# A change to a kernel

A Trainium2 kernel in raw Bass. Each change is traced through the code before it is run; then its result is given, and at the end why.

## The inputs

From the reference program:

~~~python
kernel_name = 'mk_adaln_d1_jaxref_r4_9dfe2f'
~~~

The reference program's inputs, by name, type and shape:

~~~text
L0_attn_x: float32 [4, 512, 512]
L0_attn_wq_down: float32 [512, 192]
L0_attn_wq_up: float32 [192, 2048]
L0_attn_wq_rope: float32 [192, 1024]
L0_attn_wkv_down: float32 [512, 128]
L0_attn_wk_up: float32 [128, 2048]
L0_attn_wv_up: float32 [128, 2048]
L0_attn_wk_rope: float32 [512, 64]
L0_attn_wo: float32 [2048, 512]
L0_ffn_router_w: float32 [16, 512]
L0_ffn_w_gate: float32 [16, 512, 352]
L0_ffn_w_up: float32 [16, 512, 352]
L0_ffn_w_down: float32 [16, 352, 512]
L0_ffn_sh_gate: float32 [512, 1408]
L0_ffn_sh_up: float32 [512, 1408]
L0_ffn_sh_down: float32 [1408, 512]
L0_ffn_sh_gate_w: float32 [512, 1]
L0_c: float32 [4, 512]
L0_wmod: float32 [512, 3072]
~~~

## The kernel

This version passes the check below. Parts that the changes do not touch are left out, as marked.

~~~python
from contextlib import ExitStack
import concourse.bass as bass
from concourse import mybir
F32 = mybir.dt.float32
F32R = mybir.dt.float32r
BF16 = mybir.dt.bfloat16
U32 = mybir.dt.uint32
I32 = mybir.dt.int32
ALU = mybir.AluOpType
ACT = mybir.ActivationFunctionType
AX = mybir.AxisListType
P = 128
B, L, H = 4, 512, 512
NH, HD, RD = 16, 128, 64
QR, KVR = 192, 128
E, TOPK, IM, ISH = 16, 4, 352, 1408
N = B * L
KC = H // P
TT = L // P
NT = N // P
# ... lines 21 to 25 left out
HG = 4
NG = NH // HG
# ... lines 28 to 30 left out
RW = E + 1
TS = 256
TILES = N * TOPK // TS + E
CHUNKS = TILES * TS // P
IC = [(0, 128), (128, 128), (256, 96)]
NI = len(IC)
WIDTH = [max(256, (i + 1) * P) for i in range(TT)]
def r32(ap):
    return ap.bitcast(F32)
# ... lines 40 to 43 left out
def hold(eng, sem, value, passed):
    eng.wait_ge(sem, value)
    eng.sem_inc(passed, 1)
def setup_block(nc, t, d):
    with ExitStack() as ctx:
        def sb(name, shape, dt=F32):
            return ctx.enter_context(nc.sbuf_tensor(name, shape, dt))
        def sem(name):
            return ctx.enter_context(nc.semaphore(name))
# ... lines 53 to 72 left out
        ps = ctx.enter_context(nc.psum_tensor("ps_setup", [P, 8, 512], F32))
# ... lines 74 to 80 left out
        wo_loaded = [sem(f"wo_loaded{quarter}") for quarter in range(NG)]
# ... lines 82 to 110 left out
        def load_wo(sp, quarter):
            first = quarter * HG
            sp.dma_start(wo[:, first % (2 * HG):first % (2 * HG) + HG, :],
                         d["wo"].rearrange("(h p) n -> p h n", p=HD)[:, first:first + HG, :]).then_inc(
                wo_loaded[quarter], 16)
        @block.sync
        def _(sp):
# ... lines 118 to 127 left out
            for h in range(NH):
# ... lines 129 to 131 left out
                sp.dma_start(r32(d["head_w"][h]), r32(head_w[:, h % 2, :, :].rearrange("p s c -> p (s c)"))).then_inc(
# ... lines 133 to 136 left out
            for par in range(2):
                sp.wait_ge(head_stored[par], 16 * NH // 2)
# ... lines 139 to 157 left out
        def _(act):
# ... lines 159 to 171 left out
            for dst, src, at, width in pieces:
                act.dma_start(down_raw[:, :, dst:dst + width], src[:, :, at:at + width]).then_inc(down_loaded, 16)
            act.dma_start(rw_row[0:E, :], d["router_w"]).then_inc(router_loaded, 16)
            act.dma_start(rw_row[E:RW, :], d["sh_gate_w"].rearrange("n a -> a n")).then_inc(router_loaded, 16)
            for name in ("rope_q", "rope_kc", "rope_ks"):
                act.dma_start(t[name][:, :], d[name]).then_inc(tables_loaded, 16)
            for h in range(NH):
# ... lines 179 to 182 left out
                nc.scalar.activation(head_w[:, h % 2, 2, :], ps[:, M_PS[h % 2], P:2 * P], ACT.Copy).then_inc(m_hi, 1)
                act.wait_ge(o_mm, h + 1)
                nc.scalar.activation(t["wo_hi"][:, h, :], ps[:, O_PS[h % 2], :], ACT.Copy).then_inc(o_hi, 1)
# ... lines 186 to 193 left out
        def turn(pe, h):
            if h % (NH // 2) == 0:
                pe.wait_ge(up_loaded[h // (NH // 2)], 64)
            if h >= 2:
                pe.wait_ge(turned_copied, h - 1)
            cols = slice(h * HD, (h + 1) * HD)
            bank = T_PS[h % 2]
            ident = t["ident"]
            nc.tensor.transpose(ps[:, bank, 0:P], wq_up[:, cols], ident[:, :])
            nc.tensor.transpose(ps[:, bank, P:P + QX], wq_up1[:, cols], ident[0:QX, 0:QX])
            nc.tensor.transpose(ps[:, bank, P + QX:2 * P], wq_up1[:, cols], ident[0:QX, 0:QX])
            nc.tensor.transpose(ps[:, bank, 2 * P:3 * P], wk_up[:, cols], ident[:, :])
            nc.tensor.transpose(ps[:, bank, 3 * P:4 * P], wv_up[:, cols], ident[:, :]).then_inc(turned, 1)
        @block.tensor
        def _(pe):
# ... lines 209 to 215 left out
            for h in range(NH):
# ... lines 217 to 226 left out
                if h % HG == 0:
                    pe.wait_ge(wo_loaded[h // HG], 16)
# ... lines 229 to 253 left out
        def split_products(dve, h):
            dve.wait_ge(m_hi, h + 1)
            nc.vector.tensor_tensor(head_w[:, h % 2, 1, :], ps[:, M_PS[h % 2], 0:P], r32(head_w[:, h % 2, 0, :]),
                                    ALU.subtract).then_inc(m_lo, 1)
            nc.vector.tensor_tensor(head_w[QX:P, h % 2, 2, :], ps[QX:P, M_PS[h % 2], P:2 * P],
                                    r32(head_w[QX:P, h % 2, 2, :]), ALU.subtract).then_inc(m_lo, 1)
            dve.wait_ge(rope_hi, h + 1)
            for half in range(2):
                out = slice(half * RD, (half + 1) * RD)
                nc.vector.tensor_tensor(head_w[QX:P, h % 2, 5, out], wqr1[QX:P, h * RD:(h + 1) * RD],
                                        r32(head_w[QX:P, h % 2, 5, out]), ALU.subtract).then_inc(rope1_lo, 1)
            dve.wait_ge(o_hi, h + 1)
            nc.vector.tensor_tensor(t["wo_lo"][:, h, :], ps[:, O_PS[h % 2], :], r32(t["wo_hi"][:, h, :]),
                                    ALU.subtract).then_inc(o_lo, 1)
        def take_mod(dve, j):
# ... lines 269 to 281 left out
            nc.vector.scalar_tensor_tensor(gate_abs[:, :], gate_row[:, :], -1.0, gate_row[:, :],
                                           ALU.mult, ALU.max).then_inc(gate_step, 1)
            nc.vector.tensor_scalar(gate_sgn[:, :], gate_row[:, :], 0.0, 2.0, ALU.is_ge,
                                    ALU.mult).then_inc(gate_step, 1)
# ... lines 286 to 288 left out
            nc.vector.scalar_tensor_tensor(mod_rows[:, half, :], gate_sgn[:, :], -1.0, gate_abs[:, :],
                                           ALU.add, ALU.mult).then_inc(gates_ready, 1)
        @block.vector
        def _(dve):
# ... lines 293 to 296 left out
            nc.vector.reciprocal(c_silu[:, :], c_silu[:, :]).then_inc(c_step, 1)
            dve.wait_ge(c_step, 2)
            nc.vector.tensor_tensor(c_silu[:, :], c_row[:, :], c_silu[:, :], ALU.mult).then_inc(c_step, 1)
# ... lines 300 to 305 left out
            for h in range(NH):
# ... lines 307 to 314 left out
                if h == NMOD + 1:
                    dve.wait_ge(router_mm, 1)
                    nc.vector.tensor_copy(t["router_T"][:, :, :].rearrange("p k e -> p (k e)"),
                                          ps[:, R_PS, 0:KC * RW]).then_inc(router_ready, 1)
# ... lines 319 to 322 left out
                if 2 <= h <= KC + 1:
                    dve.wait_ge(down_hi, h - 1)
                    nc.vector.tensor_tensor(t["down_lo"][:, h - 2, :], down_raw[:, h - 2, :],
                                            r32(t["down_hi"][:, h - 2, :]), ALU.subtract).then_inc(down_lo, 1)
            split_products(dve, NH - 1)
def attention_block(nc, t, d):
    with ExitStack() as ctx:
        def sb(name, shape, dt=F32):
            return ctx.enter_context(nc.sbuf_tensor(name, shape, dt))
        def sem(name):
# ... lines 333 to 347 stand in the diff
        q0_lo = sb("q0_lo", [P, L], F32R)
        q1_hi2 = sb("q1_hi2", [P, L], F32R)
        q1_lo = sb("q1_lo", [QX, L], F32R)
        kv_hi = sb("kv_hi", [P, L], F32R)
        kv_lo = sb("kv_lo", [P, L], F32R)
        kr_hi = sb("kr_hi", [P, L], F32R)
        kr_lo = sb("kr_lo", [P, L], F32R)
# ... lines 355 to 358 left out
        mod2 = r32(qc_hi[:, :, :])
        qc_lo = sb("qc_lo", [P, 2, L], F32R)
        qr_full = sb("qr_full", [P, L])
        qr_hi = sb("qr_hi", [P, 2, L], F32R)
        qr_lo = sb("qr_lo", [P, 2, L], F32R)
        mx = sb("mx", [P, 2, TT])
        nmx = sb("nmx", [P, 2, TT])
        sums = sb("sums", [P, 2, TT])
# ... lines 367 to 372 stand in the diff
        PROJ = [0, 1, 6, 7, 2]
        x_loaded = sem("x_loaded")
        ga_loaded = sem("ga_loaded")
        head_loaded = [sem(f"head_loaded{par}") for par in range(2)]
        x1_stored = sem("x1_stored")
        h2_stored = sem("h2_stored")
        mod_loaded = sem("mod_loaded")
        scaled_ready = sem("scaled_ready")
        rows_ready = sem("rows_ready")
        stats_ready = sem("stats_ready")
        mv_ready = sem("mv_ready")
# ... lines 384 to 390 stand in the diff
        h_hi_ready = sem("h_hi_ready")
        h_lo_ready = sem("h_lo_ready")
        proj_mm = sem("proj_mm")
        lat_hi = sem("lat_hi")
        lat_lo = sem("lat_lo")
        kv_full_ready = sem("kv_full_ready")
        kr_parts = sem("kr_parts")
# ... lines 398 to 400 left out
        zeros_ready = sem("zeros_ready")
        passed = {name: sem(f"passed_{name}") for name in ("sp", "pool", "dve", "act")}
        qr_mm = sem("qr_mm")
        qc_mm = sem("qc_mm")
        qr_full_ready = sem("qr_full_ready")
        qr_hi_ready = sem("qr_hi_ready")
        qr_lo_ready = sem("qr_lo_ready")
        qc_hi_ready = sem("qc_hi_ready")
        qc_lo_ready = sem("qc_lo_ready")
# ... lines 410 to 412 left out
        exp_done = sem("exp_done")
# ... lines 414 to 417 left out
        pt_lo_ready = sem("pt_lo_ready")
        ctx_mm = sem("ctx_mm")
        ctx_hi_ready = sem("ctx_hi_ready")
        ctx_lo_ready = sem("ctx_lo_ready")
        out_mm = sem("out_mm")
        gated_ready = sem("gated_ready")
# ... lines 424 to 430 stand in the diff
                for semaphore in seeded:
                    pool.sem_inc(semaphore, 1)
        def after(eng, semaphore, n):
            eng.wait_ge(semaphore, n + 1)
        block = ctx.enter_context(nc.Block())
        def steps(eng, b, step):
            step(b, 0, 0, first=True)
            with eng.Fori(0, NG - 1) as g:
# ... lines 439 to 445 stand in the diff
        def _(sp):
            def batch(b, last=False):
                hold(sp, gated_ready, 1 + b * (NG * TT), passed["sp"])
                sp.dma_start(ga_b[:, :], d["mod_rows"][bass.ds(b, 1), 0, :].to_broadcast([P, H])).then_inc(ga_loaded, 16)
                for h in range(2):
                    hold(sp, qc_mm, 1 + at_head(b, 0), passed["sp"])
                    sp.dma_start(r32(head_w[:, h, :, :].rearrange("p s c -> p (s c)")),
                                 r32(d["head_w"][h])).then_inc(head_loaded[h], 16)
                hold(sp, x1_stored, 1 + b * 16, passed["sp"])
                sp.dma_start(xt[:, :, :], d["x"][bass.ds(b, 1)].rearrange("a (t p) n -> p (a t) n", p=P)).then_inc(
                    x_loaded, 16)
                with sp.Fori(1, NH // 2) as pair:
                    for h in range(2):
                        hold(sp, qc_mm, 1 + at_head(b, pair * 2 + (h - 1)), passed["sp"])
# ... lines 460 to 469 stand in the diff
                                 ).then_inc(mod_loaded, 16)
                hold(sp, x_added, b * (NG * TT) + NG * TT, passed["sp"])
                sp.dma_start(d["x1"][bass.ds(b, 1)].rearrange("a (t p) n -> p (a t) n", p=P),
# ... lines 473 to 480 stand in the diff
            sp.dma_start(xn[:, :, :], d["x"][0].rearrange("(t p) n -> p t n", p=P)).then_inc(xn_loaded, 16)
            with sp.Fori(0, B - 1) as b:
# ... lines 483 to 504 stand in the diff
                    for tile in range(TT):
                        done = at_head(b, k) - HG + tile
# ... lines 507 to 539 stand in the diff
            def probs_high(b, k, i):
                done = at_head(b, k) * TT
                act.wait_ge(probs_T, done + (i + 1))
                if i == 0:
                    after(act, ctx_mm, at_head(b, k))
                nc.scalar.activation(pt_hi[:, 0:i + 1, i * P:(i + 1) * P],
                                     ps[:, PT, 0:(i + 1) * P].rearrange("p (k q) -> p k q", q=P),
                                     ACT.Copy).then_inc(pt_hi_ready, 1)
            def exps(b, k, par, i):
                act.wait_ge(nmx_ready, at_head(b, k) * TT + (i + 1))
# ... lines 550 to 556 stand in the diff
                    if not first:
                        probs_high(b, k - 1, i)
                    if not tail:
                        exps(b, k, j % 2, i)
                if not first:
                    after(act, ctx_mm, at_head(b, k))
# ... lines 563 to 572 stand in the diff
                act.wait_ge(v_T, b + 1)
# ... lines 574 to 592 stand in the diff
            def queries(b, k, par):
                n = at_head(b, k)
                pe.wait_ge(head_loaded[par], n * 8 + (16 - 8 * par))
                for bank, slot, mm, free in ((QRP, 3, qr_mm, qr_full_ready), (QC, 0, qc_mm, qc_lo_ready)):
# ... lines 597 to 603 left out
            def score(b, k, par, i, first):
                n = at_head(b, k)
                if i == 0:
                    after(pe, qc_lo_ready, n + 1)
                    after(pe, qr_lo_ready, n + 1)
                after(pe, exp_done, n * TT if first else n * TT + (i + 1 - TT))
# ... lines 610 to 626 left out
            def context(b, k):
# ... lines 628 to 632 left out
                for c in range(1, TT):
                    first_q = min(c, TT - 2) * P
                    three(nc, ps[:, CT, first_q:], v_hi[:, c, :], v_lo[:, c, :], pt_hi[:, c, first_q:],
                          pt_lo[:, c, first_q:], False, False)
                nc.tensor.matmul(ps[:, CT, :], v_lo[:, 0, :], pt_hi[:, 0, :], start=False,
                                 stop=True).then_inc(ctx_mm, 1)
            def project_out(b, k):
                n = at_head(b, k)
                after(pe, ctx_lo_ready, n)
                for tile in range(TT):
                    bank = PT + tile % 2
                    if tile >= 2:
                        after(pe, gated_ready, n - HG + (tile - 1))
                    for j in range(HG):
                        q = slice(tile * P, (tile + 1) * P)
                        head = bass.ds(k + (j - HG), 1) if not isinstance(k, int) else slice(k + j - HG, k + j - HG + 1)
                        w_hi, w_lo = (t[w][:, head, :].rearrange("p a n -> p (a n)") for w in ("wo_hi", "wo_lo"))
                        nc.tensor.matmul(ps[:, bank, :], ctx_hi[:, j, q], w_hi, start=(j == 0), stop=False)
                        nc.tensor.matmul(ps[:, bank, :], ctx_hi[:, j, q], w_lo, start=False, stop=False)
# ... lines 652 to 658 stand in the diff
                    if not first:
                        turn_probs(b, k - 1, (j - 1) % 2, i, after_out=(j == 1 and i == 0))
                    if not tail:
                        score(b, k, j % 2, i, first)
                if not first:
# ... lines 664 to 674 stand in the diff
                    cols = slice(m * P, (m + 1) * P)
                    for c in range(KC):
                        last = three(nc, ps[:, bank, :], t["down_hi"][:, c, cols], t["down_lo"][:, c, cols],
                                     h_hi[:, c, :], h_lo[:, c, :], c == 0, c == KC - 1)
# ... lines 679 to 742 stand in the diff
                n = at_head(b, k)
                dve.wait_ge(qr_mm, n + 1)
                after(dve, qr_lo_ready, n)
                nc.vector.tensor_tensor(qr_full[:, :], ps[:, QRP, :], t["rope_q"][:, :], ALU.mult).then_inc(
                    qr_full_ready, 1)
                after(dve, qr_full_ready, n + 1)
                nc.vector.tensor_copy(qr_hi[:, par, :], qr_full[:, :]).then_inc(qr_hi_ready, 1)
                dve.wait_ge(qc_hi_ready, n + 1)
                low(qc_lo[:, par, :], ps[:, QC, :], qc_hi[:, par, :], qc_lo_ready)
            def probs_low(b, k, i):
                dve.wait_ge(pt_hi_ready, at_head(b, k) * TT + (i + 1))
                out = (slice(None), slice(0, i + 1), slice(i * P, (i + 1) * P))
                low(pt_lo[out], ps[:, PT, 0:(i + 1) * P].rearrange("p (k q) -> p k q", q=P), pt_hi[out],
                    pt_lo_ready)
            def maxima(b, k, par, i):
                done = at_head(b, k) * TT
                dve.wait_ge(scores_mm, done + (i + 1))
                nc.vector.reduce_max(mx[:, par, i:i + 1], ps[:, S0 + i, 0:(i + 1) * P], AX.X).then_inc(mx_ready, 1)
                dve.wait_ge(mx_ready, done + (i + 1))
                nc.vector.tensor_scalar(nmx[:, par, i:i + 1], mx[:, par, i:i + 1], -SCALE, None,
                                        ALU.mult).then_inc(nmx_ready, 1)
            def normalize(b, k, par, i):
                done = at_head(b, k) * TT
                after(dve, exp_done, done + (i + 1))
                nc.vector.reciprocal(rsum[:, par, i:i + 1], sums[:, par, i:i + 1]).then_inc(rsum_ready, 1)
# ... lines 768 to 774 stand in the diff
                    if not first:
                        probs_low(b, k - 1, i)
                    if not tail:
                        maxima(b, k, j % 2, i)
                        if i > 0:
# ... lines 780 to 788 stand in the diff
                        after(dve, out_mm, done + 1)
                        if tile >= 2:
                            dve.wait_ge(x_added, done - 1)
                        nc.vector.tensor_tensor(gated[:, tile % 2, :], ps[:, PT + tile % 2, :], ga_b[:, :],
# ... lines 793 to 820 stand in the diff
                dve.wait_ge(ga_loaded, b * 16 + 16)
# ... lines 822 to 828 stand in the diff
            return outer.enter_context(nc.sbuf_tensor(name, shape, dt))
        t = {"logits": sb("logits", [P, NT, RW])}
        with ExitStack() as attn:
            def sa(name, shape, dt=F32):
                t[name] = attn.enter_context(nc.sbuf_tensor(name, shape, dt))
            sa("ident", [P, P])
            sa("eps", [P, 1])
# ... lines 836 to 838 left out
            sa("rope_kc", [P, L])
            sa("rope_ks", [P, L])
            sa("mod", [P, B, 2 * KC])
            sa("router_T", [P, KC, RW])
# ... lines 843 to 857 left out
        "before": np.tile(np.tril(np.ones((E, E), np.float32), -1).reshape(1, -1), (P, 1)),
# ... lines 859 to 869 left out
def route_block(nc, t, d):
    with ExitStack() as ctx:
        def sb(name, shape, dt=F32):
            return ctx.enter_context(nc.sbuf_tensor(name, shape, dt))
        def sem(name):
            return ctx.enter_context(nc.semaphore(name))
        expert_ids = sb("expert_ids", [P, E])
        before = sb("before", [P, E, E])
# ... lines 878 to 883 left out
        probs = sb("router_probs", [P, NT, E])
# ... lines 885 to 903 left out
        ps = ctx.enter_context(nc.psum_tensor("ps_route", [P, 2, 512], F32))
# ... lines 905 to 929 left out
        def _(act):
# ... lines 931 to 933 left out
            nc.scalar.activation(probs[:, :, :], probs[:, :, :], ACT.Exp).then_inc(exp_ready, 1)
# ... lines 935 to 942 left out
        def _(dve):
            done = [0]
            def step(ins):
                done[0] += 1
                ins.then_inc(step_done, 1)
                dve.wait_ge(step_done, done[0])
# ... lines 949 to 952 left out
            nc.vector.tensor_tensor(probs[:, :, :], logits, wide(top_logit[:, :]), ALU.subtract).then_inc(
# ... lines 954 to 976 left out
            nc.vector.tensor_tensor(member[:, :, :], member[:, :, :], chosen[:, 3, :, :], ALU.add).then_inc(
# ... lines 978 to 1012 left out
def shared_block(nc, t, d):
    with ExitStack() as ctx:
        def sb(name, shape, dt=F32):
            return ctx.enter_context(nc.sbuf_tensor(name, shape, dt))
        def sem(name):
            return ctx.enter_context(nc.semaphore(name))
        acc = t["acc"]
        h_hi = sb("h2_hi", [P, KC, N], F32R)
        h_lo = sb("h2_lo", [P, KC, N], F32R)
# ... lines 1022 to 1031 left out
        ps = ctx.enter_context(nc.psum_tensor("ps_shared", [P, 8, 512], F32))
# ... lines 1033 to 1047 left out
        def _(sp):
# ... lines 1049 to 1054 left out
            for part, name in ((h_hi, "h2_hi"), (h_lo, "h2_lo")):
                for b in range(B):
                    cols = slice(b * L, (b + 1) * L)
                    sp.dma_start(r32(part[:, :, cols]), r32(d[name][:, :, cols].rearrange("c p n -> p c n"))).then_inc(
# ... lines 1059 to 1062 left out
        def _(pool):
# ... lines 1064 to 1068 left out
            for s in range(NS):
# ... lines 1070 to 1076 left out
                nc.gpsimd.tensor_tensor(dn_lo[:, par, :, :], dn_raw[:, :, :], r32(dn_hi[:, par, :, :]),
                                        ALU.subtract).then_inc(w_lo_ready, 1)
                for tb in range(B):
                    for i, (_, rows) in enumerate(IC):
                        m = (s * B + tb) * NI + i
                        pool.wait_ge(act_hi_ready, m + 1)
                        nc.gpsimd.tensor_tensor(act_lo[0:rows, i, :], act_full[0:rows, m % 2, :],
                                                r32(act_hi[0:rows, i, :]), ALU.subtract).then_inc(act_lo_ready, 1)
# ... lines 1085 to 1088 left out
        def _(act):
            for m in range(NS * B * NI):
                i, (_, rows) = m % NI, IC[m % NI]
                act.wait_ge(up_mm, m + 1)
                nc.scalar.activation(silu[0:rows, m % 2, :], ps[0:rows, 2 * (m % 2), :], ACT.Silu).then_inc(
# ... lines 1094 to 1097 left out
                nc.scalar.activation(act_hi[0:rows, i, :], act_full[0:rows, m % 2, :], ACT.Copy).then_inc(
# ... lines 1099 to 1129 left out
        def _(dve):
            for s in range(NS):
# ... lines 1132 to 1139 left out
                for tb in range(B):
                    for i, (_, rows) in enumerate(IC):
# ... lines 1142 to 1145 left out
                        nc.vector.tensor_tensor(act_full[0:rows, m % 2, :], silu[0:rows, m % 2, :],
                                                ps[0:rows, 2 * (m % 2) + 1, :], ALU.mult).then_inc(act_full_ready, 1)
                    for i in range(TT):
                        tile = tb * TT + i
                        done = s * B * TT + tile
                        dve.wait_ge(down_mm, done + 1)
                        weight = t["shared_weight"][:, tile:tile + 1]
                        if s == 0:
                            nc.vector.tensor_scalar(acc[:, tile, :], ps[:, Y + i, :], weight, None,
                                                    ALU.mult).then_inc(y_added, 1)
                        else:
                            dve.wait_ge(y_added, done - B * TT + 1)
                            nc.vector.scalar_tensor_tensor(acc[:, tile, :], ps[:, Y + i, :], weight, acc[:, tile, :],
                                                           ALU.mult, ALU.add).then_inc(y_added, 1)
def routed_block(nc, t, d):
    with ExitStack() as ctx:
        def sb(name, shape, dt=F32):
            return ctx.enter_context(nc.sbuf_tensor(name, shape, dt))
        def sem(name):
            return ctx.enter_context(nc.semaphore(name))
# ... lines 1166 to 1171 left out
        h_hi = sb("h_tile_hi", [P, KC, TS], F32R)
        h_lo = sb("h_tile_lo", [P, KC, TS], F32R)
# ... lines 1174 to 1184 left out
        ps = ctx.enter_context(nc.psum_tensor("ps_routed", [P, 8, 512], F32))
# ... lines 1186 to 1197 left out
        h_hi_ready = sem("h_tile_hi_ready")
        h_lo_ready = sem("h_tile_lo_ready")
# ... lines 1200 to 1206 left out
        passed = {name: sem(f"passed2_{name}") for name in ("sp", "pool")}
        seeded = (gu_lo_ready, dn_lo_ready, turned, h_lo_ready, act_full_ready, act_lo_ready, down_mm,
                  y_ready, *y_stored)
        with nc.Block() as seeds:
            @seeds.gpsimd
            def _(pool):
                for semaphore in seeded:
                    pool.sem_inc(semaphore, 2)
        def after(eng, semaphore, n):
            eng.wait_ge(semaphore, n + 2)
        block = ctx.enter_context(nc.Block())
        def tiles(eng, body):
# ... lines 1219 to 1240 left out
        def _(pool):
            def gather(j, par):
# ... lines 1243 to 1248 left out
                for s in range(S):
                    nc.gpsimd.indirect_dma_start(
                        rows_in[:, par, s, :], None, d["h2_rows"],
                        bass.IndirectOffsetOnAxis(ap=index[:, par, 2 * s:2 * s + 1], axis=0)).then_inc(gathered[par], 16)
            def gu_low(j, par, c):
                pool.wait_ge(gu_hi_ready, j * KC + (c + 1))
                ins = nc.gpsimd.tensor_tensor(gu_lo[:, par, c, :], gu_raw[:, par, c, :], r32(gu_hi[:, par, c, :]),
# ... lines 1256 to 1258 left out
            def act_low(j, i):
                rows = IC[i][1]
# ... lines 1261 to 1311 left out
        def _(pe):
            def turn(j, par):
                pe.wait_ge(gathered[par], of_parity(j, par, 16 * S))
                after(pe, h_lo_ready, (j - 1) * 2 + 2)
                for c in range(KC):
                    for s in range(S):
                        at = (c % 2) * TS + s * P
                        last = nc.tensor.transpose(ps[:, T + c // 2, at:at + P],
                                                   rows_in[:, par, s, c * P:(c + 1) * P], ident[:, :])
                last.then_inc(turned, 1)
# ... lines 1322 to 1347 left out
        def _(dve):
# ... lines 1349 to 1357 left out
            def h_low(j):
                for half in range(2):
                    dve.wait_ge(h_hi_ready, j * 2 + (half + 1))
                    out = (slice(None), slice(2 * half, 2 * half + 2))
                    nc.vector.tensor_tensor(h_lo[out].rearrange("p c n -> p (c n)"), ps[:, T + half, :],
                                            r32(h_hi[out].rearrange("p c n -> p (c n)")),
                                            ALU.subtract).then_inc(h_lo_ready, 1)
            def activate(j, i):
                rows = IC[i][1]
# ... lines 1367 to 1394 left out
def combine_block(nc, t, d):
    with ExitStack() as ctx:
        def sb(name, shape, dt=F32):
            return ctx.enter_context(nc.sbuf_tensor(name, shape, dt))
        def sem(name):
            return ctx.enter_context(nc.semaphore(name))
# ... lines 1401 to 1410 left out
        def tokens(ap, b):
# ... lines 1412 to 1449 left out
        def sb(name, shape, dt=F32):
            t[name] = ctx.enter_context(nc.sbuf_tensor(name, shape, dt))
# ... lines 1452 to 1477 left out
def expert_layout(inputs):
    import numpy as np
    part = {k: np.asarray(inputs[f"L0_ffn_{k}"]) for k in ("w_gate", "w_up", "w_down", "sh_gate", "sh_up", "sh_down")}
# ... lines 1481 to 1503 left out
~~~

## The check

Each version is built for the chip and then run in the instruction-level simulator with its race detector on. The run must end, and the outputs must be finite and agree with the reference within bounds. A version can fail by a data race, a semaphore race, a deadlock, NaN or inf, wrong values, a read of memory that it has not written, or a refusal by the build. The simulator fills memory that was never written with NaN and refuses most reads of bytes that still belong to an earlier tile.

## Change 1, to the kernel above

~~~diff
--- before.py
+++ after.py
@@ -333,15 +333,16 @@
             return ctx.enter_context(nc.semaphore(name))
         xt = sb("xt", [P, TT, H])
         probs = sb("probs", [P, 2, TT, L])
-        normed, full = probs[:, 1, :, :], probs[:, 0, :, :]
+        full1 = rows = probs[:, 1, :, :]
+        full2 = probs[:, 0, :, :]
         xn = sb("xn", [P, TT, H])
         ctx_hi = sb("ctx_hi", [P, HG, L], F32R)
         ctx_lo = sb("ctx_lo", [P, HG, L], F32R)
-        h_hi, h_lo = ctx_hi, ctx_lo
+        h2_hi, h2_lo = ctx_hi, ctx_lo
         stats = sb("stats", [P, TT, 6])
-        mv = sb("mv", [P, TT, 2])
-        std = sb("std", [P, TT])
-        rstd = sb("rstd", [P, TT])
+        mv = sb("mv", [P, 2, TT, 2])
+        std = sb("std", [P, 2, TT])
+        rstd = sb("rstd", [P, 2, TT])
         mod_b = sb("mod_b", [P, 2 * KC])
         ga_b = sb("ga_b", [P, H])
         q0_hi = sb("q0_hi", [P, L], F32R)
@@ -367,6 +368,7 @@
         rsum = sb("rsum", [P, 2, TT])
         pt_hi = sb("pt_hi", [P, TT, L], F32R)
         pt_lo = sb("pt_lo", [P, TT, L], F32R)
+        h_hi, h_lo = pt_hi, pt_lo
         gated = sb("gated", [P, 2, H])
         ps = ctx.enter_context(nc.psum_tensor("ps_attn", [P, 8, 512], F32))
         QC, QRP, S0, PT, CT = 0, 1, 2, 6, 7
@@ -384,7 +386,8 @@
         xn_loaded = sem("xn_loaded")
         std_ready = sem("std_ready")
         rstd_ready = sem("rstd_ready")
-        normed_ready = sem("normed_ready")
+        xn_ready = sem("xn_ready")
+        rows_stored = sem("rows_stored")
         normed_T = sem("normed_T")
         mod_ready = sem("mod_ready")
         full_ready = sem("full_ready")
@@ -424,7 +427,7 @@
         x_added = sem("x_added")
         logits_mm = sem("logits_mm")
         logits_ready = sem("logits_ready")
-        seeded = (x1_stored, gated_ready, qc_mm, h2_stored, qr_full_ready, qc_lo_ready, exp_done, pt_lo_ready, ctx_lo_ready, logits_ready, logits_mm, h_lo_ready, qr_lo_ready, ctx_mm, out_mm)
+        seeded = (x1_stored, gated_ready, qc_mm, h2_stored, rows_stored, qr_full_ready, qc_lo_ready, exp_done, pt_lo_ready, ctx_lo_ready, logits_ready, logits_mm, h_lo_ready, qr_lo_ready, ctx_mm, out_mm)
         with nc.Block() as seeds:
             @seeds.gpsimd
             def _(pool):
@@ -439,7 +442,7 @@
                 for j in range(1, HG + 1):
                     step(b, g * HG + j, j)
             for j in range(1, HG + 1):
-                step(b, (NG - 1) * HG + j, j, last=(j >= HG - 1), tail=(j == HG))
+                step(b, (NG - 1) * HG + j, j, last=(j >= HG - 1), tail=(j == HG), ending=True)
         def at_head(b, k):
             return b * NH + k
         @block.sync
@@ -460,10 +463,9 @@
                         sp.dma_start(r32(head_w[:, h, :, :].rearrange("p s c -> p (s c)")),
                                      r32(d["head_w"][bass.ds(pair * 2 + h, 1)].rearrange("a p s -> (a p) s"))
                                      ).then_inc(head_loaded[h], 16)
-                if not last:
-                    hold(sp, normed_T, b * (2 * KC) + KC, passed["sp"])
-                    sp.dma_start(xn[:, :, :], d["x"][bass.ds(b + 1, 1)].rearrange("a (t p) n -> p (a t) n", p=P)
-                                 ).then_inc(xn_loaded, 16)
+                hold(sp, normed_T, b * (2 * KC) + KC, passed["sp"])
+                sp.dma_start(xn[:, :, :], d["x"][bass.ds(0 if last else b + 1, 1)].rearrange(
+                    "a (t p) n -> p (a t) n", p=P)).then_inc(xn_loaded, 16)
                 hold(sp, scores_mm, b * (NH * TT) + NH * TT, passed["sp"])
                 for row in range(2):
                     sp.dma_start(mod2[:, row, :], d["mod_rows"][bass.ds(b, 1), 2 + row, :].to_broadcast([P, H])
@@ -473,8 +475,8 @@
                              xt[:, :, :]).then_inc(x1_stored, 16)
                 hold(sp, rows_ready, b * TT + TT, passed["sp"])
                 sp.dma_start(d["h2_rows"][bass.ds(b * L, L)].rearrange("(t p) n -> p t n", p=P),
-                             normed[:, :, :]).then_inc(h2_stored, 16)
-                for part, ready, name in ((h_hi, h_hi_ready, "h2_hi"), (h_lo, h_lo_ready, "h2_lo")):
+                             rows).then_inc(rows_stored, 16)
+                for part, ready, name in ((h2_hi, h_hi_ready, "h2_hi"), (h2_lo, h_lo_ready, "h2_lo")):
                     hold(sp, ready, (ready is h_lo_ready) + b * (2 * KC) + 2 * KC, passed["sp"])
                     sp.dma_start(r32(d[name][:, :, bass.ds(b * L, L)].rearrange("c p n -> p c n")),
                                  r32(part[:, :, :])).then_inc(h2_stored, 16)
@@ -483,22 +485,26 @@
                 batch(b)
             batch(B - 1, last=True)
             after(sp, x1_stored, 16 * B)
-            after(sp, h2_stored, 48 * B)
+            after(sp, rows_stored, 16 * B)
+            after(sp, h2_stored, 32 * B)
         @block.gpsimd
         def _(pool):
-            nc.gpsimd.memset(r32(pt_hi[:, TT - 1, (TT - 2) * P:(TT - 1) * P]), 0.0).then_inc(zeros_ready, 1)
-            nc.gpsimd.memset(r32(pt_lo[:, TT - 1, (TT - 2) * P:(TT - 1) * P]), 0.0).then_inc(zeros_ready, 1)
-            def h_lows(r):
+            def normalize_xn(done):
+                pool.wait_ge(rstd_ready, done)
+                for i in range(TT):
+                    nc.gpsimd.tensor_scalar(xn[:, i, :], xn[:, i, :], mv[:, 0, i, 0:1], rstd[:, 0, i:i + 1],
+                                            ALU.subtract, ALU.mult).then_inc(xn_ready, 1)
+            def h_lows(r, lo, full, hi):
                 for c in range(1, KC, 2):
                     pool.wait_ge(h_hi_ready, r * KC + (c + 1))
-                    nc.gpsimd.tensor_tensor(h_lo[:, c, :], full[:, c, :], r32(h_hi[:, c, :]),
+                    nc.gpsimd.tensor_tensor(lo[:, c, :], full[:, c, :], r32(hi[:, c, :]),
                                             ALU.subtract).then_inc(h_lo_ready, 1)
             def rope_low(b, k, par):
                 n = at_head(b, k)
                 pool.wait_ge(qr_hi_ready, n + 1)
                 nc.gpsimd.tensor_tensor(qr_lo[:, par, :], qr_full[:, :], r32(qr_hi[:, par, :]),
                                         ALU.subtract).then_inc(qr_lo_ready, 1)
-            def step(b, k, j, first=False, last=False, tail=False):
+            def step(b, k, j, first=False, last=False, tail=False, ending=False):
                 if not last:
                     rope_low(b, k + 1, (j + 1) % 2)
                 if j == HG and not tail:
@@ -507,33 +513,31 @@
                         after(pool, gated_ready, done + 1)
                         nc.gpsimd.tensor_tensor(xt[:, tile, :], xt[:, tile, :], gated[:, tile % 2, :],
                                                 ALU.add).then_inc(x_added, 1)
+            normalize_xn(1)
             with pool.Fori(0, B) as b:
-                after(pool, h2_stored, b * 48)
-                h_lows(b * 2)
+                h_lows(b * 2, h_lo, full1, h_hi)
                 pool.wait_ge(kr_parts, b * 2 + 2)
-                nc.gpsimd.tensor_tensor(full[:, 3, :], full[:, 1, :], full[:, 2, :], ALU.add).then_inc(
+                nc.gpsimd.tensor_tensor(full1[:, 3, :], full1[:, 1, :], full1[:, 2, :], ALU.add).then_inc(
                     kr_full_ready, 1)
                 pool.wait_ge(lat_hi, b * 5 + 5)
-                nc.gpsimd.tensor_tensor(kr_lo[:, :], full[:, 3, :], r32(kr_hi[:, :]), ALU.subtract).then_inc(
+                nc.gpsimd.tensor_tensor(kr_lo[:, :], full1[:, 3, :], r32(kr_hi[:, :]), ALU.subtract).then_inc(
                     kr_lo_ready, 1)
+                for part in (pt_hi, pt_lo):
+                    nc.gpsimd.memset(r32(part[:, TT - 1, (TT - 2) * P:(TT - 1) * P]), 0.0).then_inc(zeros_ready, 1)
                 rope_low(b, 0, 0)
                 steps(pool, b, step)
-                for i in range(TT):
-                    pool.wait_ge(scaled_ready, b * TT + (i + 1))
-                    nc.gpsimd.tensor_tensor(normed[:, i, :], normed[:, i, :], mod2[:, 0, :], ALU.add).then_inc(
-                        rows_ready, 1)
-                h_lows(b * 2 + 1)
+                normalize_xn(b * (1 + TT) + 2)
+                h_lows(b * 2 + 1, h2_lo, full2, h2_hi)
         @block.scalar
         def _(act):
-            def deviations(r):
-                for i in range(TT):
-                    act.wait_ge(mv_ready, r * TT + (i + 1))
-                    nc.scalar.activation(std[:, i:i + 1], mv[:, i, 1:2], ACT.Sqrt, bias=t["eps"][:, :]).then_inc(
-                        std_ready, 1)
-            def h_highs(r):
+            def deviation(norm, tiles, done):
+                act.wait_ge(mv_ready, done)
+                nc.scalar.activation(std[:, norm, tiles], mv[:, norm, tiles, 1], ACT.Sqrt, bias=t["eps"][:, :]
+                                     ).then_inc(std_ready, 1)
+            def h_highs(r, hi, full):
                 for c in range(KC):
                     act.wait_ge(full_ready, r * KC + (c + 1))
-                    nc.scalar.activation(h_hi[:, c, :], full[:, c, :], ACT.Copy).then_inc(h_hi_ready, 1)
+                    nc.scalar.activation(hi[:, c, :], full[:, c, :], ACT.Copy).then_inc(h_hi_ready, 1)
             def query_high(b, k, par):
                 after(act, qc_mm, at_head(b, k) + 1)
                 nc.scalar.activation(qc_hi[:, par, :], ps[:, QC, :], ACT.Copy).then_inc(qc_hi_ready, 1)
@@ -550,7 +554,7 @@
                 nc.scalar.activation(probs[:, par, i, 0:(i + 1) * P], ps[:, S0 + i, 0:(i + 1) * P], ACT.Exp,
                                      bias=nmx[:, par, i:i + 1], scale=SCALE,
                                      accum_out=sums[:, par, i:i + 1]).then_inc(exp_done, 1)
-            def step(b, k, j, first=False, last=False, tail=False):
+            def step(b, k, j, first=False, last=False, tail=False, ending=False):
                 for i in range(TT):
                     if i == TT - 1 and not last:
                         query_high(b, k + 1, (j + 1) % 2)
@@ -563,10 +567,9 @@
                     if j == 1:
                         after(act, out_mm, at_head(b, k) - 1)
                     nc.scalar.activation(ctx_hi[:, j - 1, :], ps[:, CT, :], ACT.Copy).then_inc(ctx_hi_ready, 1)
+            deviation(0, slice(0, TT), TT)
             with act.Fori(0, B) as b:
-                deviations(b * 2)
-                after(act, h2_stored, b * 48)
-                h_highs(b * 2)
+                h_highs(b * 2, h_hi, full1)
                 for m, (out, bank) in enumerate(((q0_hi[:, :], 0), (q1_hi2[:, :], 1), (kv_hi[:, :], 6))):
                     act.wait_ge(proj_mm, b * 5 + (m + 1))
                     nc.scalar.activation(out, ps[:, bank, :], ACT.Copy).then_inc(lat_hi, 1)
@@ -574,19 +577,22 @@
                 nc.scalar.activation(v_hi[:, :, :].rearrange("p t c -> p (t c)"), ps[:, 3, :], ACT.Copy).then_inc(
                     lat_hi, 1)
                 act.wait_ge(kr_full_ready, b + 1)
-                nc.scalar.activation(kr_hi[:, :], full[:, 3, :], ACT.Copy).then_inc(lat_hi, 1)
+                nc.scalar.activation(kr_hi[:, :], full1[:, 3, :], ACT.Copy).then_inc(lat_hi, 1)
                 query_high(b, 0, 0)
+                after(act, h2_stored, b * 32)
                 steps(act, b, step)
-                deviations(b * 2 + 1)
-                h_highs(b * 2 + 1)
+                deviation(0, slice(0, TT), b * (2 * TT) + 2 * TT)
+                for i in range(TT):
+                    deviation(1, slice(i, i + 1), b * (2 * TT) + 2 * TT + (i + 1))
+                h_highs(b * 2 + 1, h2_hi, full2)
                 hold(act, logits_mm, 1 + b + 1, passed["act"])
                 nc.scalar.activation(t["logits"][:, bass.ds(b * TT, TT), :].rearrange("p t e -> p (t e)"),
                                      ps[:, PT, 0:TT * RW], ACT.Copy).then_inc(logits_ready, 1)
         @block.tensor
         def _(pe):
-            def turn(rows, i):
+            def turn(tokens, i):
                 for c in range(KC):
-                    ins = nc.tensor.transpose(ps[:, S0 + c, i * P:(i + 1) * P], rows[:, i, c * P:(c + 1) * P],
+                    ins = nc.tensor.transpose(ps[:, S0 + c, i * P:(i + 1) * P], tokens[:, i, c * P:(c + 1) * P],
                                               t["ident"][:, :])
                     if i == TT - 1:
                         ins.then_inc(normed_T, 1)
@@ -652,7 +658,7 @@
                         last = nc.tensor.matmul(ps[:, bank, :], ctx_lo[:, j, q], w_hi, start=False,
                                                 stop=(j == HG - 1))
                     last.then_inc(out_mm, 1)
-            def step(b, k, j, first=False, last=False, tail=False):
+            def step(b, k, j, first=False, last=False, tail=False, ending=False):
                 for i in range(TT):
                     if i == TT - 1 and not last:
                         queries(b, k + 1, (j + 1) % 2)
@@ -664,11 +670,10 @@
                     context(b, k - 1)
                 if j == HG:
                     project_out(b, k)
-            pe.wait_ge(zeros_ready, 2)
+            for i in range(TT):
+                pe.wait_ge(xn_ready, i + 1)
+                turn(xn, i)
             with pe.Fori(0, B) as b:
-                for i in range(TT):
-                    pe.wait_ge(normed_ready, b * (2 * TT) + (i + 1))
-                    turn(xn, i)
                 after(pe, h_lo_ready, b * (2 * KC) + KC)
                 after(pe, logits_ready, b)
                 for m, bank in enumerate(PROJ):
@@ -679,64 +684,73 @@
                     last.then_inc(proj_mm, 1)
                 pe.wait_ge(kv_full_ready, b + 1)
                 for i in range(TT):
-                    last = nc.tensor.transpose(ps[:, 3, i * P:(i + 1) * P], full[:, 0, i * P:(i + 1) * P],
+                    last = nc.tensor.transpose(ps[:, 3, i * P:(i + 1) * P], full1[:, 0, i * P:(i + 1) * P],
                                                t["ident"][:, :])
                 last.then_inc(v_T, 1)
                 pe.wait_ge(lat_lo, b * 4 + 2)
                 queries(b, 0, 0)
                 pe.wait_ge(lat_lo, b * 4 + 4)
                 pe.wait_ge(kr_lo_ready, b + 1)
+                pe.wait_ge(zeros_ready, b * 2 + 2)
                 steps(pe, b, step)
                 for i in range(TT):
                     pe.wait_ge(rows_ready, b * TT + (i + 1))
-                    turn(normed, i)
+                    turn(rows, i)
                 pe.wait_ge(full_ready, b * (2 * KC) + 2 * KC)
+                for i in range(TT):
+                    pe.wait_ge(xn_ready, b * TT + (TT + i + 1))
+                    turn(xn, i)
                 after(pe, gated_ready, b * (NG * TT) + NG * TT)
                 for i in range(TT):
                     for c in range(KC):
-                        last = nc.tensor.matmul(ps[:, PT, i * RW:(i + 1) * RW], full[:, c, i * P:(i + 1) * P],
+                        last = nc.tensor.matmul(ps[:, PT, i * RW:(i + 1) * RW], full2[:, c, i * P:(i + 1) * P],
                                                 t["router_T"][:, c, :], start=(c == 0), stop=(c == KC - 1))
                 last.then_inc(logits_mm, 1)
         @block.vector
         def _(dve):
-            def statistics(src, n, i):
+            def statistics(src, norm, i, n):
                 nc.vector.bn_stats(stats[:, i, :], src[:, i, :]).then_inc(stats_ready, 1)
                 hold(dve, stats_ready, n + (i + 1), passed["dve"])
-                nc.vector.bn_aggr(mv[:, i, :], stats[:, i, :]).then_inc(mv_ready, 1)
-            def normalize_rows(out, src, n, i):
-                dve.wait_ge(std_ready, n + (i + 1))
-                nc.vector.reciprocal(rstd[:, i:i + 1], std[:, i:i + 1]).then_inc(rstd_ready, 1)
-                dve.wait_ge(rstd_ready, n + (i + 1))
-                nc.vector.tensor_scalar(out[:, i, :], src[:, i, :], mv[:, i, 0:1], rstd[:, i:i + 1],
-                                        ALU.subtract, ALU.mult).then_inc(normed_ready, 1)
-            def h_low(r, c):
+                nc.vector.bn_aggr(mv[:, norm, i, :], stats[:, i, :]).then_inc(mv_ready, 1)
+            def inverse(norm, tiles, done):
+                dve.wait_ge(std_ready, done)
+                nc.vector.reciprocal(rstd[:, norm, tiles], std[:, norm, tiles]).then_inc(rstd_ready, 1)
+            def h_low(r, c, lo, full, hi):
                 dve.wait_ge(h_hi_ready, r * KC + (c + 1))
-                nc.vector.tensor_tensor(h_lo[:, c, :], full[:, c, :], r32(h_hi[:, c, :]), ALU.subtract).then_inc(
+                nc.vector.tensor_tensor(lo[:, c, :], full[:, c, :], r32(hi[:, c, :]), ALU.subtract).then_inc(
                     h_lo_ready, 1)
-            def take_turned(r, second):
-                after(dve, h_lo_ready, r * KC)
+            def take_first(b):
                 for c in range(KC):
-                    dve.wait_ge(normed_T, r * KC + (c + 1))
-                    if second:
-                        nc.vector.tensor_copy(full[:, c, :], ps[:, S0 + c, :]).then_inc(full_ready, 1)
-                    else:
-                        nc.vector.tensor_scalar(full[:, c, :], ps[:, S0 + c, :], mod_b[:, KC + c:KC + c + 1],
-                                                mod_b[:, c:c + 1], ALU.mult, ALU.add).then_inc(full_ready, 1)
+                    dve.wait_ge(normed_T, b * (2 * KC) + (c + 1))
+                    nc.vector.tensor_scalar(full1[:, c, :], ps[:, S0 + c, :], mod_b[:, KC + c:KC + c + 1],
+                                            mod_b[:, c:c + 1], ALU.mult, ALU.add).then_inc(full_ready, 1)
                     if c % 2 == 1:
-                        h_low(r, c - 1)
+                        h_low(b * 2, c - 1, h_lo, full1, h_hi)
+            def take_second(b):
+                for c in range(KC):
+                    dve.wait_ge(normed_T, b * (2 * KC) + (KC + c + 1))
+                    nc.vector.tensor_copy(full2[:, c, :], ps[:, S0 + c, :]).then_inc(full_ready, 1)
+                    if c % 2 == 1:
+                        h_low(b * 2 + 1, c - 1, h2_lo, full2, h2_hi)
             def finish_rows(b, tile):
-                n, done = (b * 2 + 1) * TT, (b * NH + NH) - HG + tile
+                at = b * (2 * TT) + 2 * TT
+                done = (b * NH + NH) - HG + tile
                 after(dve, gated_ready, done + 1)
                 nc.vector.tensor_tensor(xt[:, tile, :], xt[:, tile, :], gated[:, tile % 2, :], ALU.add).then_inc(
                     x_added, 1)
                 dve.wait_ge(x_added, done + 1)
-                statistics(xt, n, tile)
-                normalize_rows(normed, xt, n, tile)
+                statistics(xt, 1, tile, at)
+                dve.wait_ge(mv_ready, at + (tile + 1))
                 if tile == 0:
                     dve.wait_ge(mod_loaded, b * 32 + 32)
-                dve.wait_ge(normed_ready, n + (tile + 1))
-                nc.vector.tensor_tensor(normed[:, tile, :], normed[:, tile, :], mod2[:, 1, :], ALU.mult).then_inc(
-                    scaled_ready, 1)
+                nc.vector.scalar_tensor_tensor(rows[:, tile, :], xt[:, tile, :], mv[:, 1, tile, 0:1], mod2[:, 1, :],
+                                               ALU.subtract, ALU.mult).then_inc(scaled_ready, 1)
+                done = b * (1 + TT) + (2 + tile + 1)
+                inverse(1, slice(tile, tile + 1), done)
+                dve.wait_ge(rstd_ready, done)
+                dve.wait_ge(scaled_ready, b * TT + (tile + 1))
+                nc.vector.scalar_tensor_tensor(rows[:, tile, :], rows[:, tile, :], rstd[:, 1, tile:tile + 1],
+                                               mod2[:, 0, :], ALU.mult, ALU.add).then_inc(rows_ready, 1)
             def low(out, bank, hi, ready):
                 nc.vector.tensor_tensor(out, bank, r32(hi), ALU.subtract).then_inc(ready, 1)
             def query_rope(b, k, par):
@@ -768,7 +782,7 @@
                 dve.wait_ge(rsum_ready, done + (i + 1))
                 nc.vector.tensor_scalar(probs[:, par, i, 0:(i + 1) * P], probs[:, par, i, 0:(i + 1) * P],
                                         rsum[:, par, i:i + 1], None, ALU.mult).then_inc(probs_ready, 1)
-            def step(b, k, j, first=False, last=False, tail=False):
+            def step(b, k, j, first=False, last=False, tail=False, ending=False):
                 for i in range(TT):
                     if i == TT - 1 and not last:
                         query_rope(b, k + 1, (j + 1) % 2)
@@ -780,9 +794,16 @@
                             normalize(b, k, j % 2, i - 1)
                 if not tail:
                     normalize(b, k, j % 2, TT - 1)
+                if ending and not tail and j >= HG - 2:
+                    if j == HG - 2:
+                        dve.wait_ge(xn_loaded, b * 16 + 32)
+                    for i in range((j - HG + 2) * TT // 2, (j - HG + 3) * TT // 2):
+                        statistics(xn, 0, i, b * (2 * TT) + TT)
                 if not first:
                     dve.wait_ge(ctx_hi_ready, at_head(b, k))
                     low(ctx_lo[:, j - 1, :], ps[:, CT, :], ctx_hi[:, j - 1, :], ctx_lo_ready)
+                if tail:
+                    inverse(0, slice(0, TT), b * (1 + TT) + 2)
                 if j == HG:
                     for tile in range(TT):
                         done = at_head(b, k) - HG + tile
@@ -793,28 +814,26 @@
                                                 ALU.mult).then_inc(gated_ready, 1)
                         if tail:
                             finish_rows(b, tile)
+            dve.wait_ge(xn_loaded, 16)
+            for i in range(TT):
+                statistics(xn, 0, i, 0)
+            inverse(0, slice(0, TT), 1)
             with dve.Fori(0, B) as b:
                 nc.vector.tensor_copy(mod_b[:, :], t["mod"][:, bass.ds(b, 1), :].rearrange("p a k -> p (a k)")
                                       ).then_inc(mod_ready, 1)
                 dve.wait_ge(mod_ready, b + 1)
-                dve.wait_ge(xn_loaded, b * 16 + 16)
-                for i in range(TT):
-                    statistics(xn, b * (2 * TT), i)
-                for i in range(TT):
-                    normalize_rows(xn, xn, b * (2 * TT), i)
-                after(dve, logits_mm, b)
-                after(dve, h2_stored, b * 48)
-                take_turned(b * 2, False)
+                after(dve, rows_stored, b * 16)
+                take_first(b)
                 dve.wait_ge(lat_hi, b * 5 + 1)
                 low(q0_lo[:, :], ps[:, 0, :], q0_hi[:, :], lat_lo)
                 dve.wait_ge(lat_hi, b * 5 + 2)
                 low(q1_lo[:, :], ps[0:QX, 1, :], q1_hi2[0:QX, :], lat_lo)
                 dve.wait_ge(lat_hi, b * 5 + 3)
-                nc.vector.tensor_copy(full[:, 0, :], ps[:, 6, :]).then_inc(kv_full_ready, 1)
+                nc.vector.tensor_copy(full1[:, 0, :], ps[:, 6, :]).then_inc(kv_full_ready, 1)
                 low(kv_lo[:, :], ps[:, 6, :], kv_hi[:, :], lat_lo)
                 dve.wait_ge(proj_mm, b * 5 + 5)
-                nc.vector.tensor_tensor(full[:, 1, :], ps[:, 7, :], t["rope_kc"][:, :], ALU.mult).then_inc(kr_parts, 1)
-                nc.vector.tensor_tensor(full[:, 2, :], ps[:, 2, :], t["rope_ks"][:, :], ALU.mult).then_inc(kr_parts, 1)
+                nc.vector.tensor_tensor(full1[:, 1, :], ps[:, 7, :], t["rope_kc"][:, :], ALU.mult).then_inc(kr_parts, 1)
+                nc.vector.tensor_tensor(full1[:, 2, :], ps[:, 2, :], t["rope_ks"][:, :], ALU.mult).then_inc(kr_parts, 1)
                 dve.wait_ge(lat_hi, b * 5 + 4)
                 low(v_lo[:, :, :].rearrange("p t c -> p (t c)"), ps[:, 3, :], v_hi[:, :, :].rearrange("p t c -> p (t c)"),
                     lat_lo)
@@ -822,7 +841,7 @@
                 dve.wait_ge(x_loaded, b * 16 + 16)
                 query_rope(b, 0, 0)
                 steps(dve, b, step)
-                take_turned(b * 2 + 1, True)
+                take_second(b)
 def block_kernel(nc, d):
     with ExitStack() as outer:
         def sb(name, shape, dt=F32):
~~~

### Trace

1. The hunks in order.
 - Buffers: `normed, full` become `full1 = rows = probs[:,1]` and `full2 = probs[:,0]`. `h2_hi, h2_lo` alias `ctx_hi, ctx_lo`; `h_hi, h_lo` move to `pt_hi, pt_lo`. `mv`, `std`, `rstd` gain a norm axis.
 - Semaphores: `normed_ready` goes; `xn_ready` and `rows_stored` (seeded by 1) arrive.
 - `steps`: a flag `ending`.
 - sync: the x load is unconditional, and rows are stored on `rows_stored`.
 - gpsimd: `normalize_xn`, the memsets inside the loop, the rows add removed.
 - scalar: `deviation`, and the `h2_stored` wait moved after `query_high`.
 - tensor: `turn(xn)` before the loop and at each end of batch.
 - vector: statistics of xn inside the last steps, `inverse`, fused rows, `take_first`, `take_second`.

2. Counts of `mv_ready`. The prologue adds 4; each batch adds 4 (xn) and 4 (rows). At b=0, xn brings 8 = `b*8+8`, rows 9..12. `deviation(0)` waits for 8, and `deviation(1)` for 9..12. `statistics(xn,0,i,b*8+4)` holds `stats_ready` at 5..8, and rows use n=8, so 9..12. At b=3, 32 and 33..36. These agree.

3. Counts of `std_ready` and `rstd_ready`. Prologue 1; each batch adds 1+4. `inverse(0,…,b*5+2)` waits for 2, tiles for 3..6; at b=1, 7 and 8..11. The sums agree. `normalize_xn(b*5+2)` waits for `rstd_ready` 2. The rows scalar waits for its own `done`, 3..6.

4. Order of the vector engine in the tail. In the tail step, `inverse(0)` stands before the tiles and waits for `std_ready` 2. The scalar engine reaches `deviation(0)` after its own steps, whose tail still copies `ctx_hi`. Vector waits on `ctx_hi_ready` first and increments `ctx_lo_ready` before `inverse`. Scalar needs only `mv_ready` 8, given in steps HG-2 and HG-1. No cycle. Then `finish_rows` tile 0 gives `mv_ready` 9, scalar answers 3, and so on.

5. Does `xn` arrive in time? Sync waits `normed_T >= b*8+4`, the first turn of the batch. At b=0 the prologue turn gives 4; at b=0's end `turn(rows)` gives 8 and `turn(xn)` 12. At b=1 the load waits for 12. `xn_loaded` is 16 after the first, `b*16+32` for the next: 32 at b=0. In the last batch the load reads batch 0 again; vector's b=3 wait of 80 is met by five loads. The load waits behind the sync engine's earlier items (head loads up to pair 7, gated by `qc_mm`). Its last hold is `qc_mm` of head 13 (pair 7, h=1 gives `pair*2+0`=14). Vector step k=14 (j=HG-2) waits for xn after `query_rope` of head 15 is done; head 14 and 15 weights depend on qc_mm of heads 12 and 13, done earlier. No cycle is seen.

6. The turn order of `normed_T`. `take_first(b)` waits `b*8+c+1`; `take_second` waits `b*8+4+c+1`. Tensor turns rows, giving 5..8, waits `full_ready >= b*8+8`, then turns xn into the same S0..S0+3 banks. `full_ready` 8 comes after all four vector copies complete, in order. So the banks are free. At b=1 `take_first` waits 9..12. Good.

7. At the last batch, `turn(xn)` also runs, with `xn_ready` up to 3*4+8=20, which `normalize_xn(17)` supplies. `normed_T` ends at 36; unread. xn is finite, being batch 0 again. Pool in-place writes on xn: statistics reads finished? `rstd_ready` follows bn_aggr via std, which follows the `stats_ready` hold. Covered.

8. Do scalar operands of the pool's tensor_scalar stay live? `mv[:,0]` and `rstd[:,0]` are next rewritten at the following batch's step 14, or read earlier. At b=1 vector rewrites `mv[:,0]` far later, after `take_first` depended on `turn(xn)`, itself on `xn_ready`. Closed by that chain. `std[:,0]` is rewritten by scalar after a later `mv_ready`, with vector's inverse long past.

9. `pt_hi` as `h_hi`. Scalar writes `h_hi` for b=1 after `full_ready`; the last earlier readers of `pt_hi` are context matmuls of the last head. `full_ready` 9 follows `normed_T` 9, by tensor after `ctx_mm` in order and vector's `out_mm` wait. `h_lo` is written by vector and pool; the projections read both. Then probs_high writes `pt_hi` for head 0: it waits `probs_T`, produced by tensor after the projections. `probs_low` follows. The memsets write rows c=3, columns 256..384, of both parts, inside the `h_hi`/`h_lo` bytes the projections read. Pool issues them after `lat_hi >= b*5+5`. The fifth `lat_hi` is `kr_hi`, after `kr_full_ready`, after `kr_parts`, after `proj_mm >= b*5+5`, so all projections are done. Tensor waits `zeros_ready >= b*2+2` before the steps. Does any step write the region i=2, k=3? `pt_hi[:,0:3,256:384]` covers c 0..2 only. Good, and the memset is needed per batch now because `h_hi` covers it.

10. `h_lo_ready` counts: seeded 1, each r adds 4. Tensor waits `after(b*8+4)`. At b=0 that is 5: seed plus 4. Two engines raise it, with the full total only. The sync hold for h2_lo is `1+b*8+8`. `take_turned`'s removed `after(h_lo_ready, r*KC)` guarded `full` against pool's `h_lows` reading it. For `full2` at b: the earlier reads at b-1 and the writes by exps are chained through many waits. For `full1` at b=1: written by vector, with previous contents `rows`; readers are tensor's `turn(rows)`, closed by `normed_T`, and the store, closed by `after(dve, rows_stored, b*16)`.

11. `full2 = probs[:,0]` is it free at `take_second`? Its last earlier users are head 14's probs, parity j%2=0. The last head k=15 has j=3, parity 1; its probs live in `probs[:,1]`, that is `rows`. Rows are written in `finish_rows`, after `out_mm` of head 15, which follows turn_probs. Good. Parity 0 next: `exps` of head 0 at b=1 write `probs[:,0]` while b=0's logits matmul and `h_lows(…, full2, h2_hi)` may read `full2`. Scalar holds `logits_mm` at b's end. Pool's `h_lows` of b precedes pool's work in b+1, and `exps` need scores, which need `qr_lo_ready` from pool after. GpSimd completion is by increments; tensor's `after(h_lo_ready, 12)` needs all earlier ones too. Vector's `h_low` likewise counted.

12. Is `full1` against head 0..1 probs? Head 1 writes `probs[:,1]` while `kr_lo` reads `full1`: tensor waits `kr_lo_ready`. `v` transposes: `v_T`. Good. Rows of b=0, the store of `rows`: before `take_first` only. Closed.

13. `h2_hi = ctx_hi`. Scalar writes it after `full_ready`, after `out_mm`. Its store must end before ctx_hi of b+1 is written: scalar `after(h2_stored, b*32)` before `steps`. Vector writes `ctx_lo` without its own wait, but after `ctx_hi_ready`, which scalar raises after that wait. The store waits `h_lo_ready` before h2_lo. Two DMAs on one semaphore are awaited only at the full 32. Sound.

14. `mod2 = r32(qc_hi)`: rows read `mod2` 0 and 1 by vector in `finish_rows`. At b+1 `query_high(b,0,0)` writes `qc_hi` after `qc_mm`, after `lat_lo`, after vector's rows. Closed. Sync loads mod2 after the last `scores_mm`.

15. PSUM: removed `after(dve, logits_mm, b)`. It guarded `full` (now full2), which `take_second` rewrites much later. Logits sit in PT bank 6; projection m=2 uses 6 after `logits_ready`. `turn(xn)` writes S0..S0+3 = 2..5; `take_first` of b+1 reads them while logits go to bank 6. PROJ banks include 2, which `take_first` reads: the projections wait `h_lo_ready`, after `full_ready`. `take_first` for c=3 finishes before `h_low(2)` by vector order, and pool's low of c=3 follows `h_hi`, `full_ready`. Good. `logits_mm` by tensor after `gated_ready` count; scalar reads it.

16. Operands. ACT Sqrt with input `mv[:,norm,tiles,1]`, a strided [P,4]; output [P,4]; legal. Pool's tensor_scalar uses two fp32 pointer scalars from SBUF, no PSUM. The bias `eps` is set up earlier. vector `scalar_tensor_tensor(xt, mv, mod2)` takes fp32 all in SBUF. `pt_hi` is F32R and read by matmul; its shape [P,TT,L] equals [P,KC,L], 4 by 512. Matmul on F32R memset through `r32`: the memset did that in the passing text too, and zero is exact in either form. Space grows by 64 bytes or so.

17. Semaphore race rule: `rstd_ready`, `std_ready`, `mv_ready`, `xn_ready` each have one raiser. `x_added` is raised by pool and vector, unchanged. `scaled_ready` and `rows_ready` are now vector's alone. `zeros_ready` is pool's. Sync's final `after(rows_stored, 64)` matches 4 stores. The `xn_loaded` loads: each next load waits on `normed_T`, which follows vector's wait on the earlier one. The last load is awaited by b=3's step 14.

18. Weighing. The riskiest access is the memset into `pt_hi` and `pt_lo` while they serve as `h_hi` and `h_lo`; `pool.wait_ge(lat_hi, b * 5 + 5)` closes it through `kr_parts` and `proj_mm`. One soft spot is pool's `h_lows` reading `h_lo` neighbours, which is covered by the `h_lo_ready` totals. No fault survives, so the forecast is a pass.

Verdict before the run: it passes the check (chance of passing: 77 in 100).

### Result

The version failed with a semaphore race.

~~~text
SemaphoreRace: DVE (I-2951) increments semaphore 161:h_lo_ready from 9 to 10 and is not ordered after SP (I-1059)'s wait for it >= 9, which can be met by Pool (I-1247) (incremented it to 7), Pool (I-1251) (incremented it to 9) and also by Pool (I-1247) (incremented it to 7) and this update: on hardware the wait may pass after either.
~~~

## Trying a fix

The message concerns b=0's `hold(sp, ready, ...)` before the `h2_lo` store: 1+8=9, counting the seed and four increments from each `h_lows`/`h_low` pair. Pool's I-1247 and I-1251 are the second pair's, for c=1 and c=3. I-2951 is the vector engine's first `h_low` of b=1. It follows `turn(xn)`, `full_ready` and `h_hi_ready`, none of which waits for Pool's second pair, so it could stand in for I-1251. Before the change, `take_turned` opened with `after(dve, h_lo_ready, r * KC)`, and `after(dve, h2_stored, b * 48)` followed the hold. Both went. The vector engine has to see `b * 8 + 1` before `take_first`; this orders its increments after every counted one without waiting for the stores. Pool's b=1 increments follow through `full_ready` and `h_hi_ready`. The tensor engine's middle wait is already ordered through `normed_T`.

~~~diff
--- before.py
+++ after.py
@@ -824,4 +824,5 @@
                 dve.wait_ge(mod_ready, b + 1)
                 after(dve, rows_stored, b * 16)
+                after(dve, h_lo_ready, b * (2 * KC))
                 take_first(b)
                 dve.wait_ge(lat_hi, b * 5 + 1)
~~~

At b=1 the new wait is for 9, the full total of b=0, so the next increment cannot stand in for one of Pool's. At b=0 the seed meets it. Pool's late `h_lows` needs only `h_hi_ready` and its own earlier `normalize_xn`, neither of which waits for the vector engine's next batch, so no cycle arises. No memory is added. The remaining risk is another fault among the many moved buffers that this race hid. Chance of passing: 85 in 100.

The patched version passed the check.

The pass confirms that the added line ends the reported race and that nothing it hid fails the check; the patched version was not run on a chip. It cures the fault. All of the vector engine's `full1` writes now wait for Pool's lows of the previous batch, as they did before the change. By the code, waiting inside `take_first`, just before its first `h_low`, would order the increments too and leave the first two chunks free of that wait.

## Why change 1 failed

An increment that a `>=` wait did not count is safe when it is ordered after the wait or after the increments that the wait counted. Of the two removed vector waits named above, the one on `h2_stored` gave the first order and the one in `take_turned` the second; either was enough. The code settles harm: on a chip SP could store `h2_lo` with chunk 3 still holding `ctx_lo` data (not run).

The trace in hindsight. Step 10 went wrong. It noticed that "`take_turned`'s removed `after(h_lo_ready, r*KC)` guarded `full`" and tested only the buffer, not the semaphore. It also said "Two engines raise it, with the full total only", which assumes that 9 always means the seed and the first eight lows. That holds only if vector's fifth low cannot precede Pool's fourth.

Step 17 then listed semaphores with one raiser and left out `h_lo_ready`, which vector and Pool both raise, as they do the `x_added` that it did name. Step 13's "The store waits `h_lo_ready` before h2_lo" rests on the same count. Step 18 repeats the error when it calls its soft spot "covered by the `h_lo_ready` totals" and concludes that no fault survives. It also misnames that spot: `h_lows` reads `full` and `hi` and only writes `lo`. Step 8 has a slip on which nothing turns: `rstd[:,0]` is rewritten by `inverse(0, ...)` in the tail step, not at step 14.

Step 11's `after(h_lo_ready, 12)`, a total of 13 with the seed, is sound for the tensor engine but orders nothing for vector's earlier increment.

To carry over. When a change removes a wait, on whatever semaphore, look at each remaining wait on a semaphore that several engines increment. Every increment that such a `>=` wait does not count and that could stand in for a counted one must be ordered after the wait or after the increments that it counts. Check this apart from whether the buffers are free.
